# A change to a kernel

A Trainium2 kernel in raw Bass. Each change is traced through the code before it is run; then its result is given, and at the end why.

## The inputs

From the reference program:

~~~python
kernel_name = 'mk_seq_preln_d1_jaxref_r4_a0181b'
_drawn_inputs = setup_inputs
def setup_inputs(seed: int=0):
    np.random.seed(seed)
    _w = jnp.asarray
    def _L0_attn_setup():
        import jax, jax.numpy as jnp
        import numpy as np
        import math
        D_MODEL = 256
        NUM_HEADS = 16
        D_K = D_MODEL // NUM_HEADS
        THETA = 10000.0
        MAX_SEQ_LEN = 512
        B, S = (2, 512)
        def _trunc_normal(key, shape, std):
            x = jax.random.normal(key, shape, dtype=jnp.float32) * std
            return jnp.clip(x, -3.0 * std, 3.0 * std)
        def _rope(x):
            seq_len, d_k = (x.shape[-2], x.shape[-1])
            freqs = 1.0 / THETA ** (jnp.arange(0, d_k, 2, dtype=jnp.float32) / d_k)
            angles = jnp.arange(seq_len, dtype=jnp.float32)[:, None] * freqs[None, :]
            cos, sin = (jnp.cos(angles), jnp.sin(angles))
            x_even, x_odd = (x[..., 0::2], x[..., 1::2])
            x_even_rot = x_even * cos - x_odd * sin
            x_odd_rot = x_even * sin + x_odd * cos
            out = jnp.stack([x_even_rot, x_odd_rot], axis=-1)
            return out.reshape(x.shape)
        key = jax.random.key(seed)
        kx, kq, kk, kv, ko = jax.random.split(key, 5)
        std = math.sqrt(2.0 / (D_MODEL + D_MODEL))
        return {'x': jax.random.normal(kx, (B, S, D_MODEL), dtype=jnp.float32), 'Wq': _trunc_normal(kq, (D_MODEL, D_MODEL), std), 'Wk': _trunc_normal(kk, (D_MODEL, D_MODEL), std), 'Wv': _trunc_normal(kv, (D_MODEL, D_MODEL), std), 'Wo': _trunc_normal(ko, (D_MODEL, D_MODEL), std)}
    _L0_attn_in = _L0_attn_setup()
    def _L0_ffn_setup():
        import jax, jax.numpy as jnp
        import numpy as np
        B, S, D = (4, 512, 256)
        N_EXPERTS, EXPERT_SIZE = (16, 64)
        WIDTH = N_EXPERTS * EXPERT_SIZE
        key = jax.random.key(seed)
        k_x, k_w1, k_w2, k_g = jax.random.split(key, 4)
        x = jax.random.normal(k_x, (B, S, D), dtype=jnp.float32)
        w1 = jax.random.normal(k_w1, (D, WIDTH), dtype=jnp.float32) / np.sqrt(D).astype(np.float32)
        b1 = jnp.zeros((WIDTH,), dtype=jnp.float32)
        w2 = jax.random.normal(k_w2, (WIDTH, D), dtype=jnp.float32) / np.sqrt(WIDTH).astype(np.float32)
        b2 = jnp.zeros((D,), dtype=jnp.float32)
        return {'x': x, 'w1': w1, 'b1': b1, 'w2': w2, 'b2': b2}
    _L0_ffn_in = _L0_ffn_setup()
    _d = {'L0_attn_x': _L0_attn_in['x'], 'L0_attn_Wq': _L0_attn_in['Wq'], 'L0_attn_Wk': _L0_attn_in['Wk'], 'L0_attn_Wv': _L0_attn_in['Wv'], 'L0_attn_Wo': _L0_attn_in['Wo'], 'L0_ffn_w1': _L0_ffn_in['w1'], 'L0_ffn_b1': _L0_ffn_in['b1'], 'L0_ffn_w2': _L0_ffn_in['w2'], 'L0_ffn_b2': _L0_ffn_in['b2']}
    _x0 = _d['L0_attn_x']
    _d['L0_attn_x'] = jax.random.normal(jax.random.fold_in(jax.random.key(seed), 1), (4, 2048, 256), dtype=_x0.dtype)
    del _x0
    return _d
def setup_inputs(seed=0):
    import zlib
    import numpy as np
    out = dict(_drawn_inputs(seed))
    spreads = {'L0_ffn_b1': (0.0, 0.1), 'L0_ffn_b2': (0.0, 0.1)}
    factors = {}
    for name, (base, spread) in spreads.items():
        noise = np.random.default_rng([zlib.crc32(name.encode()), seed]).standard_normal(out[name].shape)
        drawn = base * np.exp(spread * noise) if base else spread * noise
        out[name] = jnp.asarray(drawn.astype(out[name].dtype))
    for name, factor in factors.items():
        out[name] = (out[name] * factor).astype(out[name].dtype)
    return out
~~~

## The kernel

This version passes the check below. Parts that the changes do not touch are left out, as marked.

~~~python
from contextlib import ExitStack
import numpy as np
import concourse.bass as bass
from concourse import mybir
ALU = mybir.AluOpType
ACT = mybir.ActivationFunctionType
AX = mybir.AxisListType
F32 = mybir.dt.float32
F16 = mybir.dt.float16
BF16 = mybir.dt.bfloat16
P = 128
B, S, D, H, F = 4, 2048, 256, 16, 1024
DK = D // H
CH = 512
NC = S // CH
TPC = CH // P
NCHUNK = B * NC
KD = D // P
KF = F // P
G = 4
NG = H // G
GC = G * DK
NIT = B * NG
EPS = 1e-5
SX = 64.0
SH = 16.0
SQK = SX * SX
# ... lines 28 to 33 stand in the diff
HALF_STEP = CHUNK_END[NC // 2 - 1] + 1
UNITS = G * NS
MASKED = -1e30
def terms(a_hi, a_lo, b_hi, b_lo):
    return ((a_hi, b_hi), (a_hi, b_lo), (a_lo, b_hi))
def stage1(nc, x, w_qkv, cos_d, sin_d, ident_d, qk_d, v_d):
    with ExitStack() as ctx:
        def sb(name, shape, dt):
            return ctx.enter_context(nc.sbuf_tensor(name, shape, dt))
        def sem(name):
            return ctx.enter_context(nc.semaphore(name))
        NW = 3 * D
        w_f = sb("s1_w_f", [P, KD, NW], F32)
        w_hi = sb("s1_w_hi", [P, KD, NW], F16)
        w_lo = sb("s1_w_lo", [P, KD, NW], F16)
        cos = sb("s1_cos", [P, S], F32)
        sin = sb("s1_sin", [P, S], F32)
        ident = sb("s1_ident", [P, P], F32)
        eps = sb("s1_eps", [P, 1], F32)
        xin = sb("s1_xin", [P, 2, TPC, D], F32)
        xn = sb("s1_xn", [P, 2, TPC, D], F32)
        stats = sb("s1_stats", [P, 2, TPC, 6], F32)
        mv = sb("s1_mv", [P, 2, TPC, 2], F32)
        std = sb("s1_std", [P, 2, TPC], F32)
        rstd = sb("s1_rstd", [P, 2, TPC], F32)
        xt_hi = sb("s1_xt_hi", [P, 2, KD, CH], F16)
        xt_lo = sb("s1_xt_lo", [P, 2, KD, CH], F16)
        rot_a = sb("s1_rot_a", [P, NG, CH], F32)
        rot_b = sb("s1_rot_b", [P, NG, CH], F32)
        r_hi = sb("s1_r_hi", [P, NG, CH], F16)
        r_lo = sb("s1_r_lo", [P, NG, CH], F16)
        vst = sb("s1_vst", [P, 2, TPC, H, 2 * DK], F32)
        ps = ctx.enter_context(nc.psum_tensor("s1_ps", [P, 8, CH], F32))
        XT_BANK, QK_BANK, V_BANK = 0, 2, 6
        const_in = sem("s1_const_in")
        whi_done, w_done, preset = sem("s1_whi_done"), sem("s1_w_done"), sem("s1_preset")
        x_in = [sem(f"s1_x_in{p}") for p in range(2)]
        stats_done, mv_done, std_done = sem("s1_stats_done"), sem("s1_mv_done"), sem("s1_std_done")
        rstd_done, xn_done = sem("s1_rstd_done"), sem("s1_xn_done")
        xt_ready, xhi_done, xlo_done = sem("s1_xt_ready"), sem("s1_xhi_done"), sem("s1_xlo_done")
        qk_ready, v_ready = sem("s1_qk_ready"), sem("s1_v_ready")
        rot_read, rotsin_done, rot_done = sem("s1_rot_read"), sem("s1_rotsin_done"), sem("s1_rot_done")
        rhi_done, rlo_done = sem("s1_rhi_done"), sem("s1_rlo_done")
        v_copied = sem("s1_v_copied")
        qk_out = [sem(f"s1_qk_out{g}") for g in range(NG)]
        v_out = [sem(f"s1_v_out{p}") for p in range(2)]
        block = ctx.enter_context(nc.Block())
        @block.sync
        def _(sp):
# ... lines 83 to 88 stand in the diff
                sp.dma_start(dst, src).then_inc(const_in, 16)
            load_x(1, 1)
            def chunks(b, last):
                for cc in range(NC):
# ... lines 93 to 119 stand in the diff
                pe.wait_ge(xn_done, n + 1)
                pe.wait_ge(xlo_done, n)
                for k in range(KD):
                    for t in range(TPC):
                        last = nc.tensor.transpose(ps[:, XT_BANK + k, t * P:(t + 1) * P],
                                                   xn[:, p, t, k * P:(k + 1) * P], ident[:])
                last.then_inc(xt_ready, 1)
            def project_qk(n, p, g):
                pe.wait_ge(rot_read, NG * n + g + 1)
                mm = [(w, xt, k) for w, xt in terms(w_hi, w_lo, xt_hi, xt_lo) for k in range(KD)]
                for q, (w, xt, k) in enumerate(mm):
                    last = nc.tensor.matmul(ps[:, QK_BANK + g], w[:, k, 2 * GC * g:2 * GC * (g + 1)], xt[:, p, k],
                                            start=q == 0, stop=q == len(mm) - 1)
                last.then_inc(qk_ready, 1)
            def project_v(n, p):
                for pair in range(2):
                    pe.wait_ge(v_copied, 2 * n + pair + 1)
                    for t in range(2):
                        mm = [(xt, w, k) for xt, w in terms(xt_hi, xt_lo, w_hi, w_lo) for k in range(KD)]
                        for q, (xt, w, k) in enumerate(mm):
                            tt = 2 * pair + t
                            last = nc.tensor.matmul(ps[:, V_BANK + pair, t * D:(t + 1) * D],
# ... lines 142 to 155 left out
            pe.wait_ge(const_in, 64)
# ... lines 157 to 159 left out
                chunks(b, False)
            chunks(B - 1, True)
        @block.vector
        def _(dve):
            def statistics(n, p, use):
# ... lines 165 to 179 stand in the diff
                last.then_inc(xn_done, 1)
            def split_xt(n, p):
                dve.wait_ge(xhi_done, n + 1)
                for k in range(KD):
                    last = nc.vector.tensor_tensor(xt_lo[:, p, k], ps[:, XT_BANK + k], xt_hi[:, p, k], ALU.subtract)
                last.then_inc(xlo_done, 1)
            def rope(n, cc, g):
                tok = slice(cc * CH, (cc + 1) * CH)
                dve.wait_ge(qk_ready, NG * n + g + 1)
                dve.wait_ge(rlo_done, NG * n + g + 1)
# ... lines 190 to 192 left out
            def split_rot(n, g):
                dve.wait_ge(rhi_done, NG * n + g + 1)
                nc.vector.tensor_tensor(r_lo[:, g], rot_a[:, g], r_hi[:, g], ALU.subtract).then_inc(rlo_done, 1)
            def chunks(b, last):
                for cc in range(NC):
                    n, p = NC * b + cc, cc % 2
                    more = not (last and cc == NC - 1)
                    if more:
                        statistics(n + 1, 1 - p, (2 * b + (cc + 1) // 2))
                        dve.wait_ge(stats_done, TPC * (n + 2))
                    rope(n, cc, 0)
                    if more:
                        normalize(n + 1, 1 - p)
# ... lines 206 to 212 left out
                    split_rot(n, 2)
                    split_rot(n, 3)
            dve.sem_inc(rot_read, NG)
            dve.sem_inc(rlo_done, NG)
            nc.vector.memset(eps[:], EPS / SX ** 2).then_inc(preset, 1)
# ... lines 218 to 224 stand in the diff
                                           SX, w_hi[:].rearrange("p k n -> p (k n)"), ALU.mult, ALU.subtract
                                           ).then_inc(w_done, 1)
            with dve.Fori(0, B - 1) as b:
                chunks(b, False)
            chunks(B - 1, True)
        @block.gpsimd
        def _(pool):
            pool.wait_ge(const_in, 64)
            with pool.Fori(0, B) as b:
                for cc in range(NC):
                    for g in range(NG):
                        u = NG * (NC * b + cc) + g
                        tok = slice(cc * CH, (cc + 1) * CH)
                        pool.wait_ge(rot_read, u + 1 + NG)
# ... lines 239 to 242 left out
        def _(act):
# ... lines 244 to 246 left out
                                     ).then_inc(std_done, 1)
            def hi_xt(n, p):
                act.wait_ge(xt_ready, n + 1)
                for k in range(KD):
                    last = nc.scalar.copy(xt_hi[:, p, k], ps[:, XT_BANK + k])
# ... lines 252 to 262 stand in the diff
            def chunks(b, last):
                for cc in range(NC):
                    n, p = NC * b + cc, cc % 2
                    more = not (last and cc == NC - 1)
                    if more:
# ... lines 268 to 271 left out
                    for g in range(1, NG):
                        hi_rot(n, b, g)
                    for pair in range(2):
                        stage_v(n, b, cc, pair)
            act.sem_inc(v_copied, 2)
            act.wait_ge(preset, 2)
            std_of(0, 0)
            hi_xt(0, 0)
            act.wait_ge(const_in, 64)
# ... lines 281 to 284 left out
def stage2(nc, ident_d, mask_d, qk_d, v_d, att_d):
    with ExitStack() as ctx:
        def sb(name, shape, dt):
            return ctx.enter_context(nc.sbuf_tensor(name, shape, dt))
        def sem(name):
# ... lines 290 to 298 stand in the diff
        qmax = sb("s2_qmax", [P, 2, G * 8], F32)
        nrow = sb("s2_nrow", [G * 8, 2, P], F16)
        prob = sb("s2_prob", [P, 2, G, CH], F32)
        o_sb = sb("s2_o", [P, 2, CH], F32)
        ot = sb("s2_ot", [P, 2, CH // 32, 32], F32)
        rsum = sb("s2_rsum", [P, 2, CH // 32], F32)
        yt = sb("s2_yt", [P, 2, CH // 32, 32], F32)
        y_sb = sb("s2_y", [P, 2, CH], F32)
        y_hi = sb("s2_y_hi", [P, 2, CH], F16)
# ... lines 308 to 313 stand in the diff
        a_in = [sem(f"s2_a_in{p}") for p in range(2)]
        m_ready, m_read = sem("s2_m_ready"), sem("s2_m_read")
        qmax_done = sem("s2_qmax_done")
        rows_in = [sem(f"s2_rows_in{h}") for h in range(2)]
        s_ready, p_done = sem("s2_s_ready"), sem("s2_p_done")
        pv_done, o_copied = sem("s2_pv_done"), sem("s2_o_copied")
        ot_done, rsum_done, yt_done = sem("s2_ot_done"), sem("s2_rsum_done"), sem("s2_yt_done")
        y_done, yhi_done, ylo_done = sem("s2_y_done"), sem("s2_yhi_done"), sem("s2_ylo_done")
        y_out = [sem(f"s2_y_out{p}") for p in range(2)]
# ... lines 323 to 327 left out
        def rows_use(i, half):
            s = (ROWS1_STEP, ROWS2_STEP)[half]
            return M_BEFORE + i * M_ITER + G * (s + 1) + (half == 0)
# ... lines 331 to 335 left out
        def rows_bank(half):
            s = (ROWS1_STEP, ROWS2_STEP)[half]
            return bank_of(G * (s + 1) + (half == 0))
# ... lines 339 to 342 left out
        def qtile(s):
            c, kb = STEPS[s]
            return TPC * c + kb // (c + 1), kb % (c + 1)
        block = ctx.enter_context(nc.Block())
# ... lines 347 to 369 stand in the diff
                for hl, src in ((1, y_lo), (0, y_hi)):
                    dst = att_d[hl, bass.ds(i, 1), :, c * CH:(c + 1) * CH].rearrange("a p t -> (a p) t")
                    sp.dma_start(dst, src[:, c % 2]).then_inc(y_out[c % 2], 16)
            def iteration(i, p, first=False, last=False, load2=True):
                if load2:
                    sp.wait_ge(m_ready, M_BEFORE + i * M_ITER)
                    load_m(i + 2, p)
                rows(i, p, 1, second_rows_use(i, last))
                if not first:
                    store(i - 1, NC - 1)
                if not last:
                    if not first:
                        sp.wait_ge(pv_done, NS * i + 2)
                    load_a(i + 1, 1 - p)
                store(i, 0)
                if not last:
# ... lines 386 to 396 stand in the diff
            with sp.Fori(1, NIT - 3, 2) as i:
                iteration(i, 1)
                iteration(i + 1, 0)
            iteration(NIT - 3, 1)
            iteration(NIT - 2, 0, load2=False)
            iteration(NIT - 1, 1, last=True, load2=False)
            store(NIT - 1, NC - 1)
            for p in range(2):
                sp.wait_ge(y_out[p], 16 * 2 * NIT * NC // 2)
        @block.tensor
        def _(pe):
            def max_tile(p, s, j, use, bank):
                qt, kc = qtile(s)
                w = min(CH, (qt + 1) * P - kc * CH)
# ... lines 411 to 418 stand in the diff
            def max_rows(half, use, bank, qmax_count):
                pe.wait_ge(qmax_done, qmax_count)
                pe.wait_ge(m_read, use + 1)
                nc.tensor.transpose(ps[0:G * 8, bank, 0:P], qmax[:, half, :], const_f[:, 0]).then_inc(m_ready, 1)
            def score_tile(i, p, s, j):
# ... lines 424 to 434 stand in the diff
                last.then_inc(s_ready, 1)
            def pv_step(i, p, s):
                c, kb = STEPS[s]
                q0 = max(0, kb - TPC * c) * P
                if kb == 0:
                    pe.wait_ge(o_copied, NC * i + c)
                pe.wait_ge(p_done, ST * i + G * s + G + G)
                for j in range(G):
                    last = nc.tensor.matmul(ps[32 * j:32 * j + 32, O_BANK, q0:CH], v[:, p, kb, j, :],
# ... lines 444 to 450 stand in the diff
                        pe.wait_ge(rows_in[1], 16 * G * (i + 1))
                    for j in range(G):
                        score_tile(i, p, s, j)
                        if not last:
                            if s == 0 and j == 0:
                                pe.wait_ge(m_in[1 - p], 128 * (use + (1 if p else 0) + 1))
# ... lines 457 to 459 left out
                    elif not first:
# ... lines 461 to 466 left out
            pe.wait_ge(const_in, 32)
            pe.wait_ge(const_done, 1)
            pe.wait_ge(m_in[0], 128)
            for s in range(NS):
                for j in range(G):
                    use = G * s + j + (s > ROWS1_STEP)
                    max_tile(0, s, j, use, M_BANK + use % NM)
                if s == ROWS1_STEP:
                    use = G * (s + 1)
                    max_rows(0, use, M_BANK + use % NM, 1)
            iteration(0, 0, 0, first=True)
            with pe.Fori(0, NIT // 2 - 1) as u:
                iteration(2 * u + 1, 1, u)
                iteration(2 * u + 2, 0, u + 1)
            iteration(NIT - 1, 1, NIT // 2 - 1, last=True)
            pv_step(NIT - 1, 1, NS - 1)
        @block.vector
        def _(dve):
            def max_of_tile(s, j, use, bank, first=False):
                qt, kc = qtile(s)
                w = min(CH, (qt + 1) * P - kc * CH)
                dve.wait_ge(m_ready, use + 1)
                nc.vector.tensor_reduce(part[:, qt // 8, j, qt % 8, kc:kc + 1], ps[:, bank, 0:w], AX.X, ALU.max
                                        ).then_inc(m_read, 1)
            def max_of_half(half, read):
                dve.wait_ge(m_read, read)
                nc.vector.tensor_reduce(qmax[:, half, :], part[:, half].rearrange("p j q k -> p (j q) k"), AX.X, ALU.max
                                        ).then_inc(qmax_done, 1)
            def rows_out(i, half, use, bank):
                dve.wait_ge(m_ready, use + 1)
                dve.wait_ge(rows_in[half], 16 * G * i)
                nc.vector.tensor_scalar(nrow[:, half, :], ps[0:G * 8, bank, 0:P], -1.0 / SQK, None, ALU.mult
                                        ).then_inc(m_read, 1)
            def turn(i, c):
# ... lines 501 to 503 left out
                nc.vector.reciprocal(rsum[:, c % 2, :], ot[:, c % 2, :, DK]).then_inc(rsum_done, 1)
            def turn_back(i, c):
                dve.wait_ge(yt_done, NC * i + c + 1)
                nc.vector.transpose(y_sb[:, c % 2], yt[:, c % 2].rearrange("p b r -> p (b r)")).then_inc(y_done, 1)
            def iteration(i, p, first=False, last=False):
                for s in range(NS):
# ... lines 510 to 514 left out
                    if s == ROWS2_STEP:
                        rows_out(i, 1, second_rows_use(i, last), second_rows_bank(last))
                        if not first:
                            turn(i - 1, NC - 1)
                    if s == 3 and not first:
# ... lines 520 to 522 left out
                    if s == ROWS1_STEP and not last:
                        rows_out(i + 1, 0, rows_use(i, 0), rows_bank(0))
                    for c in range(NC - 1):
                        if s == CHUNK_END[c] + 3:
                            turn(i, c)
# ... lines 528 to 538 stand in the diff
                    max_of_tile(s, j, use, M_BANK + use % NM)
                if s == HALF_STEP:
                    max_of_half(0, NM + G * HALF_STEP)
                if s == ROWS1_STEP:
                    use = G * (s + 1)
                    rows_out(0, 0, use, M_BANK + use % NM)
            iteration(0, 0, first=True)
            with dve.Fori(0, NIT // 2 - 1) as u:
                iteration(2 * u + 1, 1)
                iteration(2 * u + 2, 0)
            iteration(NIT - 1, 1, last=True)
            turn(NIT - 1, NC - 1)
            turn_back(NIT - 1, NC - 1)
        @block.scalar
        def _(act):
# ... lines 554 to 557 left out
            def y_split(i, c):
                act.wait_ge(y_done, NC * i + c + 1)
                act.wait_ge(y_out[c % 2], 32 * (2 * i + c // 2))
                nc.scalar.copy(y_hi[:, c % 2], y_sb[:, c % 2]).then_inc(yhi_done, 1)
            def iteration(i, first=False):
                for s in range(NS):
                    c, kb = STEPS[s]
                    q0 = max(0, kb - TPC * c) * P
                    act.wait_ge(pv_done, NS * i + s + 1)
                    for j in range(G):
                        act.wait_ge(s_ready, ST * i + G * s + j + 1)
                        nc.scalar.activation(prob[:, s % 2, j, q0:CH], ps[:, S_BANK + j, q0:CH], ACT.Exp,
                                             scale=1.0 / (SQK * DK ** 0.5)).then_inc(p_done, 1)
                    if s == 0 and not first:
                        copy_o(i - 1, NC - 1)
                    if s == 5 and not first:
# ... lines 574 to 579 left out
            act.sem_inc(p_done, G)
            iteration(0, first=True)
            with act.Fori(0, NIT // 2 - 1) as u:
                iteration(2 * u + 1)
                iteration(2 * u + 2)
            iteration(NIT - 1)
            copy_o(NIT - 1, NC - 1)
# ... lines 587 to 592 stand in the diff
                for c in range(NC):
                    pool.wait_ge(rsum_done, NC * i + c + 1)
                    nc.gpsimd.tensor_tensor(yt[:, c % 2], ot[:, c % 2],
                                            rsum[:, c % 2, :].unsqueeze(2).to_broadcast([P, CH // 32, 32]), ALU.mult
                                            ).then_inc(yt_done, 1)
                    pool.wait_ge(yhi_done, NC * i + c + 1)
                    nc.gpsimd.tensor_tensor(y_lo[:, c % 2], y_sb[:, c % 2], y_hi[:, c % 2], ALU.subtract).then_inc(ylo_done, 1)
def stage3(nc, x, att_d, wo, w1, b1, w2, b2, ident_d, out):
    with ExitStack() as ctx:
        def sb(name, shape, dt):
            return ctx.enter_context(nc.sbuf_tensor(name, shape, dt))
        def sem(name):
            return ctx.enter_context(nc.semaphore(name))
# ... lines 606 to 608 left out
        wo_hi, wo_lo = sb("s3_wo_hi", [P, KD, D], F16), sb("s3_wo_lo", [P, KD, D], F16)
        w1_hi, w1_lo = sb("s3_w1_hi", [P, KD, F], F16), sb("s3_w1_lo", [P, KD, F], F16)
        w2_hi, w2_lo = sb("s3_w2_hi", [P, KF, D], F16), sb("s3_w2_lo", [P, KF, D], F16)
# ... lines 612 to 616 left out
        xin = sb("s3_xin", [P, 2, TPC, D], F32)
        att_hi, att_lo = sb("s3_att_hi", [P, 2, KD, CH], F16), sb("s3_att_lo", [P, 2, KD, CH], F16)
        x2 = sb("s3_x2", [P, 2, TPC, D], F32)
        x2b = sb("s3_x2b", [P, 2, TPC, D], F32)
        xn = sb("s3_xn", [P, 2, TPC, D], F32)
        stats = sb("s3_stats", [P, 2, TPC, 6], F32)
        mv = sb("s3_mv", [P, 2, TPC, 2], F32)
        std = sb("s3_std", [P, 2, TPC], F32)
        rstd = sb("s3_rstd", [P, 2, TPC], F32)
        xt_hi, xt_lo = sb("s3_xt_hi", [P, 2, KD, CH], F16), sb("s3_xt_lo", [P, 2, KD, CH], F16)
        h_f = sb("s3_h_f", [P, 2, CH], F32)
        h_hi, h_lo = sb("s3_h_hi", [P, 2, KF, CH], F16), sb("s3_h_lo", [P, 2, KF, CH], F16)
        y = sb("s3_y", [P, 2, TPC, D], F32)
        ps = ctx.enter_context(nc.psum_tensor("s3_ps", [P, 8, CH], F32))
        A_BANK, XT_BANK, H_BANK, Y_BANK = 0, 2, 4, 6
        w_in, whi_done, w_done, preset = sem("s3_w_in"), sem("s3_whi_done"), sem("s3_w_done"), sem("s3_preset")
        x_in = [sem(f"s3_x_in{p}") for p in range(2)]
        att_in = [sem(f"s3_att_in{p}") for p in range(2)]
        a_ready, x2_done, x2b_done = sem("s3_a_ready"), sem("s3_x2_done"), sem("s3_x2b_done")
        stats_done, mv_done, std_done = sem("s3_stats_done"), sem("s3_mv_done"), sem("s3_std_done")
        rstd_done, xn_done = sem("s3_rstd_done"), sem("s3_xn_done")
        xt_ready, xhi_done, xlo_done = sem("s3_xt_ready"), sem("s3_xhi_done"), sem("s3_xlo_done")
        h_ready, h_done, hhi_done, hlo_done = sem("s3_h_ready"), sem("s3_h_done"), sem("s3_hhi_done"), sem("s3_hlo_done")
        y_ready, y_done = sem("s3_y_ready"), sem("s3_y_done")
        y_out = [sem(f"s3_y_out{p}") for p in range(2)]
        NPAIR = NCHUNK // 2
        block = ctx.enter_context(nc.Block())
        @block.sync
        def _(sp):
            def load_x(n, p):
                sp.dma_start(xin[:, p], x[bass.ds(n * CH, CH), :].rearrange("(t p) d -> p t d", p=P)
                             ).then_inc(x_in[p], 16)
            def load_att(b, cc, p):
                for dst, hl in ((att_hi, 0), (att_lo, 1)):
                    for g in range(NG):
                        src = att_d[hl, bass.ds(NG * b + g, 1), :, cc * CH:(cc + 1) * CH].rearrange(
                            "a (j r) t -> (a j) r t", r=2 * DK)[:, 0:DK, :]
                        sp.dma_start(dst[GC * (g % 2):GC * (g % 2 + 1), p, g // 2, :], src).then_inc(att_in[p], 16)
            def step(b, cc, last):
                n, p = NC * b + cc, cc % 2
                if not (last and cc >= NC - 2):
                    sp.wait_ge(x2_done, 2 * (n + 1) + 2)
                    load_x(n + 2, p)
                    if cc + 2 < NC:
                        load_att(b, cc + 2, p)
# ... lines 662 to 668 stand in the diff
            load_att(0, 0, 0)
            sp.dma_start(wo_f[:], wo.rearrange("(k p) n -> p k n", p=P)).then_inc(w_in, 16)
            sp.dma_start(ident[:], ident_d).then_inc(w_in, 16)
            sp.dma_start(w1_f[:], w1.rearrange("(k p) n -> p k n", p=P)).then_inc(w_in, 16)
            sp.dma_start(w2_f[:], w2.rearrange("(k p) n -> p k n", p=P)).then_inc(w_in, 16)
            sp.dma_start(b1_in[:], b1).then_inc(w_in, 16)
            sp.dma_start(b2_all[:], b2.rearrange("(a d) -> a d", a=1).to_broadcast([P, D])).then_inc(w_in, 16)
            load_x(1, 1)
            load_att(0, 1, 1)
            with sp.Fori(0, B - 1) as b:
                for cc in range(NC):
                    step(b, cc, False)
# ... lines 681 to 687 stand in the diff
                pe.wait_ge(att_in[p], 16 * 2 * NG * (use + 1))
                for pair in range(2):
                    pe.wait_ge(x2_done, 2 * n + pair + 1)
                    for t in range(2):
                        tt = 2 * pair + t
                        mm = [(a, w, k) for a, w in terms(att_hi, att_lo, wo_hi, wo_lo) for k in range(KD)]
                        for q, (a, w, k) in enumerate(mm):
                            last = nc.tensor.matmul(ps[:, A_BANK + pair, t * D:(t + 1) * D],
# ... lines 696 to 698 left out
            def transposes(n, p):
                pe.wait_ge(xn_done, n + 1)
                pe.wait_ge(xlo_done, n)
                for k in range(KD):
                    for t in range(TPC):
                        last = nc.tensor.transpose(ps[:, XT_BANK + k, t * P:(t + 1) * P],
                                                   xn[:, p, t, k * P:(k + 1) * P], ident[:])
                last.then_inc(xt_ready, 1)
            def ffn1(n, p):
                pe.wait_ge(xlo_done, n + 1)
                for f in range(KF):
                    pe.wait_ge(h_done, KF * n + f + 1)
                    mm = [(w, a, k) for w, a in terms(w1_hi, w1_lo, xt_hi, xt_lo) for k in range(KD)]
                    for q, (w, a, k) in enumerate(mm):
                        last = nc.tensor.matmul(ps[:, H_BANK + f % 2], w[:, k, f * P:(f + 1) * P], a[:, p, k],
                                                start=q == 0, stop=q == len(mm) - 1)
                    last.then_inc(h_ready, 1)
# ... lines 716 to 722 stand in the diff
                        for q, (a, w, k) in enumerate(mm):
                            last = nc.tensor.matmul(ps[:, Y_BANK + pair, t * D:(t + 1) * D],
                                                    a[:, p, k, tt * P:(tt + 1) * P], w[:, k],
                                                    start=q == 0, stop=q == len(mm) - 1)
                    last.then_inc(y_ready, 1)
# ... lines 728 to 738 left out
            with pe.Fori(0, NPAIR - 1) as u:
                step(2 * u, 0, u)
                step(2 * u + 1, 1, u + 1)
            step(NCHUNK - 2, 0, NPAIR - 1)
            step(NCHUNK - 1, 1, 0, last=True)
        @block.vector
        def _(dve):
            def residual(n, p, use):
# ... lines 747 to 753 stand in the diff
                                                   ALU.mult, ALU.add).then_inc(x2_done, 1)
            def statistics(n, p):
                dve.wait_ge(x2_done, 2 * (n + 1) + 2)
                for t in range(TPC):
                    nc.vector.bn_stats(stats[:, p, t, :], x2[:, p, t, :]).then_inc(stats_done, 1)
            def normalize(n, p):
                for t in range(TPC):
                    last = nc.vector.bn_aggr(mv[:, p, t, :], stats[:, p, t, :])
                last.then_inc(mv_done, 1)
                dve.wait_ge(std_done, n + 1)
                nc.vector.reciprocal(rstd[:, p, :], std[:, p, :]).then_inc(rstd_done, 1)
                dve.wait_ge(rstd_done, n + 1)
                for t in range(TPC):
                    last = nc.vector.tensor_scalar(xn[:, p, t, :], x2[:, p, t, :], mv[:, p, t, 0:1],
                                                   rstd[:, p, t:t + 1], ALU.subtract, ALU.mult)
                last.then_inc(xn_done, 1)
# ... lines 770 to 774 left out
            def split_h(n, p, f):
                dve.wait_ge(h_done, KF * n + f + 1 + 2)
                nc.vector.tensor_copy(h_hi[:, p, f], h_f[:, f % 2]).then_inc(hhi_done, 1)
                dve.wait_ge(hhi_done, KF * n + f + 1)
                nc.vector.tensor_tensor(h_lo[:, p, f], h_f[:, f % 2], h_hi[:, p, f], ALU.subtract).then_inc(hlo_done, 1)
# ... lines 780 to 787 stand in the diff
                                                   ALU.mult, ALU.add).then_inc(y_done, 1)
            def step(n, p, use, next_use, last=False):
                if not last:
                    residual(n + 1, 1 - p, next_use)
                split_h(n, p, 0)
                if not last:
                    statistics(n + 1, 1 - p)
                    dve.wait_ge(stats_done, TPC * (n + 2))
                split_h(n, p, 1)
                if not last:
                    normalize(n + 1, 1 - p)
                for f in range(2, KF):
                    split_h(n, p, f)
# ... lines 801 to 806 stand in the diff
            dve.wait_ge(w_in, 96)
            nc.vector.tensor_scalar(b1_s[:], b1_in[:], SH, None, ALU.mult).then_inc(preset, 1)
            for q, (f, hi, lo) in enumerate(((wo_f, wo_hi, wo_lo), (w1_f, w1_hi, w1_lo), (w2_f, w2_hi, w2_lo))):
                dve.wait_ge(whi_done, q + 1)
# ... lines 811 to 814 left out
            dve.wait_ge(stats_done, TPC)
            normalize(0, 0)
            split_xt(0, 0)
            with dve.Fori(0, NPAIR - 1) as u:
                step(2 * u, 0, u, u)
                step(2 * u + 1, 1, u, u + 1)
            step(NCHUNK - 2, 0, NPAIR - 1, NPAIR - 1)
            step(NCHUNK - 1, 1, NPAIR - 1, 0, last=True)
        @block.scalar
        def _(act):
# ... lines 825 to 828 left out
            def hi_xt(n, p):
                act.wait_ge(xt_ready, n + 1)
# ... lines 831 to 833 left out
            def relu(n, f):
                act.wait_ge(h_ready, KF * n + f + 1)
                act.wait_ge(hlo_done, KF * n + f + 1)
                nc.scalar.activation(h_f[:, f % 2], ps[:, H_BANK + f % 2], ACT.Relu, bias=b1_s[:, f:f + 1],
                                     scale=SH / SQK).then_inc(h_done, 1)
# ... lines 839 to 847 left out
            act.sem_inc(h_done, 2)
            act.wait_ge(preset, 2)
# ... lines 850 to 854 left out
            with act.Fori(0, NPAIR - 1) as u:
                step(2 * u, 0)
                step(2 * u + 1, 1)
            step(NCHUNK - 2, 0)
            step(NCHUNK - 1, 1, last=True)
        @block.gpsimd
        def _(pool):
# ... lines 862 to 868 stand in the diff
            pool.wait_ge(w_in, 96)
            add_b2(0, 0)
            add_b2(1, 1)
            with pool.Fori(1, NPAIR) as u:
# ... lines 873 to 880 stand in the diff
    stage3(nc, x, att_d, wo, w1, b1, w2, b2, ident_d, out)
def shape_constants():
    freqs = (1.0 / np.float32(10000.0) ** (np.arange(0, DK, 2, dtype=np.float32) / np.float32(DK))).astype(np.float32)
    angles = freqs[(np.arange(P) % DK) // 2][:, None] * np.arange(S, dtype=np.float32)[None, :]
# ... lines 885 to 890 left out
def kernel(L0_attn_x, L0_attn_Wq, L0_attn_Wk, L0_attn_Wv, L0_attn_Wo, L0_ffn_w1, L0_ffn_b1, L0_ffn_w2, L0_ffn_b2):
# ... lines 892 to 895 left out
    for g in range(NG):
        cols += [wq[:, GC * g:GC * (g + 1)], wk[:, GC * g:GC * (g + 1)]]
    arrays = {
        "x": np.asarray(L0_attn_x).reshape(B * S, D),
# ... lines 900 to 907 left out
    args = [nc.dram_tensor(name, a.shape, mybir.dt.from_np(a.dtype), kind="ExternalInput").ap()
            for name, a in arrays.items()]
    out = nc.dram_tensor("out", (B * S, D), F32, kind="ExternalOutput").ap()
    layer(nc, *args, out)
    r = run_bass_kernel_spmd(nc, [arrays], core_ids=[0])
    return r.results[0]["out"].reshape(B, S, D)
~~~

## The check

Each version is built for the chip and then run in the instruction-level simulator with its race detector on. The run must end, and the outputs must be finite and agree with the reference within bounds. A version can fail by a data race, a semaphore race, a deadlock, NaN or inf, wrong values, a read of memory that it has not written, or a refusal by the build. The simulator fills memory that was never written with NaN and refuses most reads of bytes that still belong to an earlier tile. The race detector takes semaphore waits and drains, with what follows from them, as order. Queue order serves between TensorE's matmuls and transposes, except in the row-tile case below; on another engine it does not order a compute instruction's write after an earlier compute instruction's read, whatever the distance. It also counts as data races, when nothing orders them, two engines on one PSUM bank and 32-partition quadrant, reads included; two matmuls from different row tiles of one tiling mode into one bank and quadrant; and two Pool instructions in which different Q7 cores both read or both write the same 16 partitions, the cores being counted from each operand's start partition. A wait on an engine's compute instruction covers its earlier compute instructions. Most reads of SBUF or PSUM bytes last written under another tensor's name are refused, padding included.

## Change 1, to the kernel above

~~~diff
--- before.py
+++ after.py
@@ -28,6 +28,8 @@
 ROLE_ROWS = 3 * DK
 MAXROW = ROLE_ROWS
 HROWS = 64
+MROWS = 32 * (G - 1) + DK
+AROWS = HROWS + MAXROW + 1
 STEPS = [(c, kb) for c in range(NC) for kb in range(TPC * (c + 1))]
 NS = len(STEPS)
 CHUNK_END = [max(s for s in range(NS) if STEPS[s][0] == c) for c in range(NC)]
@@ -83,6 +85,10 @@
             def load_x(n, p):
                 sp.dma_start(xin[:, p], x[bass.ds(n * CH, CH), :].rearrange("(t p) d -> p t d", p=P)
                              ).then_inc(x_in[p], 16)
+            for g in range(NG):
+                sp.sem_inc(qk_out[g], 32)
+            for p in range(2):
+                sp.sem_inc(v_out[p], 16)
             load_x(0, 0)
             for dst, src in ((ident[:], ident_d), (w_f[:], w_qkv.rearrange("(k p) n -> p k n", p=P)),
                              (cos[:], cos_d), (sin[:], sin_d)):
@@ -93,27 +99,24 @@
                     n = NC * b + cc
                     for g in range(NG):
                         sp.wait_ge(rlo_done, NG * (n + 1) + g + 1)
-                        for qk, lo_roles, hi_roles in ((0, (1,), (0, 2)), (1, (2,), (0, 1))):
-                            for src, roles in ((r_hi, hi_roles), (r_lo, lo_roles)):
-                                for r in roles:
-                                    dst = qk_d[bass.ds(NG * b + g, 1), qk, :, DK * r:DK * (r + 1),
-                                               cc * CH:(cc + 1) * CH].rearrange("a j d t -> (a j) d t")
-                                    sp.dma_start(dst, src[GC * qk:GC * (qk + 1), g, :]).then_inc(qk_out[g], 16)
+                        for hl, src in ((1, r_lo), (0, r_hi)):
+                            dst = qk_d[bass.ds(NG * b + g, 1), :, hl, :, cc * CH:(cc + 1) * CH].rearrange(
+                                "a q r t -> (a q) r t")
+                            sp.dma_start(dst, src[:, g, :]).then_inc(qk_out[g], 16)
                         if g == 0 and not (last and cc >= NC - 2):
                             sp.wait_ge(xn_done, n + 1)
                             load_x(n + 2, cc % 2)
                     sp.wait_ge(v_copied, 2 * (n + 1) + 2)
-                    for g in range(NG):
-                        dst = v_d[bass.ds(NG * b + g, 1), :, TPC * cc:TPC * (cc + 1), :].rearrange("a p t n -> (a p) t n")
-                        src = vst[:, cc % 2, :, G * g:G * (g + 1), :].rearrange("p t j e -> p t (j e)")
-                        sp.dma_start(dst, src).then_inc(v_out[cc % 2], 16)
+                    dst = v_d[:, TPC * cc:TPC * (cc + 1), bass.ds(NG * b, NG), :].rearrange("p t g n -> p t (g n)")
+                    src = vst[:, cc % 2].rearrange("p t h e -> p t (h e)")
+                    sp.dma_start(dst, src).then_inc(v_out[cc % 2], 16)
             with sp.Fori(0, B - 1) as b:
                 chunks(b, False)
             chunks(B - 1, True)
             for g in range(NG):
-                sp.wait_ge(qk_out[g], 96 * NCHUNK)
+                sp.wait_ge(qk_out[g], 32 * (NCHUNK + 1))
             for p in range(2):
-                sp.wait_ge(v_out[p], 16 * NG * NCHUNK // 2)
+                sp.wait_ge(v_out[p], 16 * (NCHUNK // 2 + 1))
         @block.tensor
         def _(pe):
             def transposes(n, p):
@@ -165,15 +168,15 @@
                 dve.wait_ge(x_in[p], 16 * (use + 1))
                 for t in range(TPC):
                     nc.vector.bn_stats(stats[:, p, t, :], xin[:, p, t, :]).then_inc(stats_done, 1)
-            def normalize(n, p, first=False):
+            def normalize(n, p):
                 for t in range(TPC):
                     last = nc.vector.bn_aggr(mv[:, p, t, :], stats[:, p, t, :])
                 last.then_inc(mv_done, 1)
                 dve.wait_ge(std_done, n + 1)
                 nc.vector.reciprocal(rstd[:, p, :], std[:, p, :]).then_inc(rstd_done, 1)
                 dve.wait_ge(rstd_done, n + 1)
-                if not first:
-                    dve.wait_ge(xt_ready, n - 1)
+                if not isinstance(n, int) or n > 1:
+                    dve.wait_ge(xt_ready, n)
                 for t in range(TPC):
                     last = nc.vector.tensor_scalar(xn[:, p, t, :], xin[:, p, t, :], mv[:, p, t, 0:1],
                                                    rstd[:, p, t:t + 1], ALU.subtract, ALU.mult)
@@ -218,7 +221,7 @@
             nc.vector.memset(vst[:], 1.0 / SX).then_inc(preset, 1)
             statistics(0, 0, 0)
             dve.wait_ge(stats_done, TPC)
-            normalize(0, 0, first=True)
+            normalize(0, 0)
             split_xt(0, 0)
             dve.wait_ge(whi_done, 1)
             nc.vector.scalar_tensor_tensor(w_lo[:].rearrange("p k n -> p (k n)"), w_f[:].rearrange("p k n -> p (k n)"),
@@ -252,11 +255,11 @@
                 last.then_inc(xhi_done, 1)
             def hi_rot(n, b, g):
                 act.wait_ge(rot_done, NG * n + g + 1)
-                act.wait_ge(qk_out[g], 96 * n)
+                act.wait_ge(qk_out[g], 32 * (n + 1))
                 nc.scalar.copy(r_hi[:, g], rot_a[:, g]).then_inc(rhi_done, 1)
             def stage_v(n, b, cc, pair):
                 act.wait_ge(v_ready, 2 * n + pair + 1)
-                act.wait_ge(v_out[cc % 2], 16 * NG * (2 * b + cc // 2))
+                act.wait_ge(v_out[cc % 2], 16 * (2 * b + cc // 2 + 1))
                 nc.scalar.activation(vst[:, cc % 2, 2 * pair:2 * pair + 2, :, 0:DK],
                                      ps[:, V_BANK + pair].rearrange("p (t h e) -> p t h e", t=2, e=DK),
                                      ACT.Copy, scale=1.0 / SQK).then_inc(v_copied, 1)
@@ -290,9 +293,9 @@
             return ctx.enter_context(nc.semaphore(name))
         const_f = sb("s2_const_f", [P, 3, P], F32)
         const_b = sb("s2_const_b", [P, 3, P], BF16)
-        mq = sb("s2_mq", [P, 2, S], F16)
+        mq = sb("s2_mq", [P, 2, G, S], F16)
         mk = sb("s2_mk", [P, 2, S], F16)
-        aq = sb("s2_aq", [P, 2, G // 2, S], F16)
+        aq = sb("s2_aq", [P, 2, G, S], F16)
         ak = sb("s2_ak", [P, 2, G // 2, S], F16)
         v = sb("s2_v", [P, 2, S // P, G, 2 * DK], F32)
         part = sb("s2_part", [P, 2, G, 8, NC], F32)
@@ -308,6 +311,7 @@
         y_lo = sb("s2_y_lo", [P, 2, CH], F16)
         ps = ctx.enter_context(nc.psum_tensor("s2_ps", [P, 8, CH], F32))
         M_BANK, NM, S_BANK, O_BANK = 0, 3, 3, 7
+        A_DMAS = 2 * 3 * 2 + 1
         identb, mask_qk, mask_kq = const_b[:, 0], const_b[:, 1], const_b[:, 2]
         const_in, const_done, preset = sem("s2_const_in"), sem("s2_const_done"), sem("s2_preset")
         m_in = [sem(f"s2_m_in{p}") for p in range(2)]
@@ -347,23 +351,26 @@
         @block.sync
         def _(sp):
             def load_m(i, p):
-                for dst, qk in ((mq, 0), (mk, 1)):
-                    for j in range(G):
-                        sp.dma_start(dst[32 * j:32 * j + DK, p, :],
-                                     qk_d[bass.ds(i, 1), qk, j, 0:DK, :].rearrange("a r t -> (a r) t")
-                                     ).then_inc(m_in[p], 16)
+                for j in range(G):
+                    rows = slice(32 * j, 32 * j + DK)
+                    for qk, dst in ((0, mq[rows, p, j]), (1, mk[rows, p])):
+                        src = qk_d[bass.ds(i, 1), qk, 0, DK * j:DK * (j + 1), :].rearrange("a r t -> (a r) t")
+                        sp.dma_start(dst, src).then_inc(m_in[p], 16)
             def load_a(i, p):
-                for dst, qk in ((aq, 0), (ak, 1)):
-                    for jj in range(2):
-                        src = qk_d[bass.ds(i, 1), qk].rearrange("a (jp jj) r t -> (a jj) r jp t", jj=2)
-                        sp.dma_start(dst[HROWS * jj:HROWS * jj + ROLE_ROWS, p], src[jj]).then_inc(a_in[p], 16)
+                for qk, roles in ((0, (0, 1, 0)), (1, (0, 0, 1))):
+                    for r, hl in enumerate(roles):
+                        for jj in range(2):
+                            rows = slice(HROWS * jj + DK * r, HROWS * jj + DK * (r + 1))
+                            dst = ak[rows, p] if qk else aq[rows, p, jj:G:2]
+                            src = qk_d[bass.ds(i, 1), qk, hl].rearrange("a (jp jj r) t -> (a jj) r jp t", jj=2, r=DK)
+                            sp.dma_start(dst, src[jj]).then_inc(a_in[p], 16)
                 sp.dma_start(v[:, p].rearrange("p k j e -> p k (j e)"),
-                             v_d[bass.ds(i, 1)].rearrange("a p k n -> (a p) k n")).then_inc(a_in[p], 16)
+                             v_d[:, :, bass.ds(i, 1), :].rearrange("p k a n -> p k (a n)")).then_inc(a_in[p], 16)
             def rows(i, p, half, use):
                 sp.wait_ge(m_read, NM + use + 1)
                 for j in range(G):
                     row = HROWS * (j % 2) + MAXROW
-                    sp.dma_start(aq[row:row + 1, p, j // 2, half * S // 2:(half + 1) * S // 2],
+                    sp.dma_start(aq[row:row + 1, p, j, half * S // 2:(half + 1) * S // 2],
                                  nrow[8 * j:8 * j + 8, half, :]).then_inc(rows_in[half], 16)
             def store(i, c):
                 sp.wait_ge(ylo_done, NC * i + c + 1 + 2)
@@ -386,11 +393,12 @@
                     rows(i + 1, 1 - p, 0, rows_use(i, 0))
                 store(i, 1)
                 store(i, 2)
+            sp.wait_ge(preset, 3)
             load_m(0, 0)
             sp.dma_start(const_f[:, 0], ident_d).then_inc(const_in, 16)
             sp.dma_start(const_f[:, 1:3], mask_d.rearrange("m p n -> p m n")).then_inc(const_in, 16)
             load_m(1, 1)
-            sp.wait_ge(preset, 2)
+            sp.wait_ge(preset, 6)
             load_a(0, 0)
             rows(0, 0, 0, M_BEFORE - 1)
             iteration(0, 0, first=True)
@@ -411,8 +419,8 @@
                 diagonal = kc == qt // TPC
                 out = ps[:, bank, 0:w]
                 pe.wait_ge(m_read, use + 1)
-                last = nc.tensor.matmul(out, mq[32 * j:32 * j + DK, p, qt * P:(qt + 1) * P],
-                                        mk[32 * j:32 * j + DK, p, kc * CH:kc * CH + w], start=True, stop=not diagonal)
+                last = nc.tensor.matmul(out, mq[0:MROWS, p, j, qt * P:(qt + 1) * P],
+                                        mk[0:MROWS, p, kc * CH:kc * CH + w], start=True, stop=not diagonal)
                 if diagonal:
                     last = nc.tensor.matmul(ps[:, bank, w - P:w], identb, mask_qk, start=False, stop=True)
                 last.then_inc(m_ready, 1)
@@ -424,11 +432,10 @@
                 c, kb = STEPS[s]
                 q0 = max(0, kb - TPC * c) * P
                 diagonal = kb >= TPC * c
-                base = HROWS * (j % 2)
                 pe.wait_ge(p_done, ST * i + G * s + j + 1)
                 last = nc.tensor.matmul(ps[:, S_BANK + j, q0:CH],
-                                        ak[base:base + MAXROW + 1, p, j // 2, kb * P:(kb + 1) * P],
-                                        aq[base:base + MAXROW + 1, p, j // 2, c * CH + q0:(c + 1) * CH],
+                                        ak[0:AROWS, p, j // 2, kb * P:(kb + 1) * P],
+                                        aq[0:AROWS, p, j, c * CH + q0:(c + 1) * CH],
                                         start=True, stop=not diagonal)
                 if diagonal:
                     last = nc.tensor.matmul(ps[:, S_BANK + j, q0:q0 + P], identb, mask_kq, start=False, stop=True)
@@ -444,7 +451,7 @@
                                             prob[:, s % 2, j, q0:CH], start=kb == 0, stop=kb == TPC * (c + 1) - 1)
                 last.then_inc(pv_done, 1)
             def iteration(i, p, use, first=False, last=False):
-                pe.wait_ge(a_in[p], 80 * (use + 1))
+                pe.wait_ge(a_in[p], A_DMAS * 16 * (use + 1))
                 pe.wait_ge(rows_in[0], 16 * G * (i + 1))
                 for s in range(NS):
                     if s == HALF_STEP:
@@ -528,11 +535,13 @@
                         if s == CHUNK_END[c] + 5:
                             turn_back(i, c)
             dve.sem_inc(m_read, NM)
+            for p in range(2):
+                nc.vector.memset(mq[:, p], 0.0).then_inc(preset, 1)
+            nc.vector.memset(mk[:], 0.0).then_inc(preset, 1)
             nc.vector.memset(part[:], -3e38).then_inc(preset, 1)
-            nc.vector.memset(ak[:], SQK).then_inc(preset, 1)
             dve.wait_ge(const_in, 32)
             nc.vector.tensor_copy(const_b[:], const_f[:]).then_inc(const_done, 1)
-            dve.wait_ge(preset, 2)
+            dve.wait_ge(preset, 4)
             for s in range(NS):
                 for j in range(G):
                     use = G * s + j + (s > ROWS1_STEP)
@@ -587,6 +596,8 @@
             y_split(NIT - 1, NC - 1)
         @block.gpsimd
         def _(pool):
+            nc.gpsimd.memset(aq[:], 0.0).then_inc(preset, 1)
+            nc.gpsimd.memset(ak[:], SQK).then_inc(preset, 1)
             pool.sem_inc(pv_done, 2)
             pool.sem_inc(ylo_done, 2)
             with pool.Fori(0, NIT) as i:
@@ -662,7 +673,7 @@
                     else:
                         load_att(b + 1, cc + 2 - NC, p)
                 for pair in range(2):
-                    sp.wait_ge(y_done, 2 * n + pair + 1)
+                    sp.wait_ge(y_done, 2 * n + pair + 1 + 2)
                     sp.dma_start(out[bass.ds(n * CH + pair * 2 * P, 2 * P), :].rearrange("(t p) d -> p t d", p=P),
                                  y[:, p, 2 * pair:2 * pair + 2]).then_inc(y_out[p], 16)
             load_x(0, 0)
@@ -681,7 +692,7 @@
             for cc in range(NC):
                 step(B - 1, cc, True)
             for p in range(2):
-                sp.wait_ge(y_out[p], 16 * 2 * NPAIR)
+                sp.wait_ge(y_out[p], 32 * (NPAIR + 1))
         @block.tensor
         def _(pe):
             def project(n, p, use):
@@ -716,7 +727,7 @@
             def ffn2(n, p):
                 pe.wait_ge(hlo_done, KF * (n + 1) + 2)
                 for pair in range(2):
-                    pe.wait_ge(y_done, 2 * n)
+                    pe.wait_ge(y_done, 2 * n + pair + 1)
                     for t in range(2):
                         tt = 2 * pair + t
                         mm = [(a, w, k) for k in range(KF) for a, w in terms(h_hi, h_lo, w2_hi, w2_lo)]
@@ -747,7 +758,7 @@
                 dve.wait_ge(x_in[p], 16 * (use + 1))
                 for pair in range(2):
                     dve.wait_ge(a_ready, 2 * n + pair + 1)
-                    dve.wait_ge(x2b_done, 2 * use)
+                    dve.wait_ge(x2b_done, n + 1)
                     nc.vector.scalar_tensor_tensor(x2[:, p, 2 * pair:2 * pair + 2].rearrange("p t d -> p (t d)"),
                                                    ps[:, A_BANK + pair], 1.0 / SQK,
                                                    xin[:, p, 2 * pair:2 * pair + 2].rearrange("p t d -> p (t d)"),
@@ -780,8 +791,8 @@
             def output(n, p, use):
                 for pair in range(2):
                     dve.wait_ge(y_ready, 2 * n + pair + 1)
-                    dve.wait_ge(x2b_done, n + 1)
-                    dve.wait_ge(y_out[p], 32 * use)
+                    dve.wait_ge(x2b_done, n + 1 + 2)
+                    dve.wait_ge(y_out[p], 32 * (use + 1))
                     nc.vector.scalar_tensor_tensor(y[:, p, 2 * pair:2 * pair + 2].rearrange("p t d -> p (t d)"),
                                                    ps[:, Y_BANK + pair], 1.0 / (SH * SX),
                                                    x2b[:, p, 2 * pair:2 * pair + 2].rearrange("p t d -> p (t d)"),
@@ -801,6 +812,10 @@
                 if not last:
                     split_xt(n + 1, 1 - p)
                 output(n, p, use)
+            dve.sem_inc(x2b_done, 2)
+            dve.sem_inc(y_done, 2)
+            for p in range(2):
+                dve.sem_inc(y_out[p], 32)
             dve.sem_inc(x2_done, 2)
             dve.sem_inc(hlo_done, 2)
             nc.vector.memset(eps[:], EPS / SX ** 2).then_inc(preset, 1)
@@ -862,7 +877,7 @@
             def add_b2(n, p):
                 pool.wait_ge(x2_done, 2 * (n + 1) + 2)
                 if not isinstance(n, int) or n > 1:
-                    pool.wait_ge(y_done, 2 * (n - 1))
+                    pool.wait_ge(y_done, 2 * n)
                 for t in range(TPC):
                     last = nc.gpsimd.tensor_tensor(x2b[:, p, t], x2[:, p, t], b2_all[:], ALU.add)
                 last.then_inc(x2b_done, 1)
@@ -873,8 +888,8 @@
                 add_b2(2 * u, 0)
                 add_b2(2 * u + 1, 1)
 def layer(nc, x, wqkv, wo, w1, b1, w2, b2, cos_d, sin_d, ident_d, mask_d, out):
-    qk_d = nc.dram_tensor("qk_scratch", (NIT, 2, G, ROLE_ROWS, S), F16, kind="Internal").ap()
-    v_d = nc.dram_tensor("v_scratch", (NIT, P, S // P, G * 2 * DK), F32, kind="Internal").ap()
+    qk_d = nc.dram_tensor("qk_scratch", (NIT, 2, 2, GC, S), F16, kind="Internal").ap()
+    v_d = nc.dram_tensor("v_scratch", (P, S // P, NIT, G * 2 * DK), F32, kind="Internal").ap()
     att_d = nc.dram_tensor("att_scratch", (2, NIT, P, S), F16, kind="Internal").ap()
     stage1(nc, x, wqkv, cos_d, sin_d, ident_d, qk_d, v_d)
     stage2(nc, ident_d, mask_d, qk_d, v_d, att_d)
~~~

### Trace

1. The diff in order:
 - Constants `MROWS` = 32·3+16 = 112 and `AROWS` = 64+48+1 = 113.
 - Stage 1 SP: `sem_inc` of 32 on each `qk_out[g]` and 16 on each `v_out[p]`; two q/k stores per (n, g) and one v store per chunk; new end waits.
 - Stage 1 DVE: `normalize` waits `xt_ready` for `n`. ACT: waits on `qk_out` and `v_out` shift.
 - Stage 2: `mq` and `aq` gain a G axis; `load_m`, `load_a` and `rows` change; max and score matmuls contract from partition 0.
 - Stage 2 presets: DVE memsets `mq[:, 0]`, `mq[:, 1]`, `mk` and `part`; Pool memsets `aq` and `ak`. All six increment `preset`. SP waits 3, then 6; DVE waits 4.
 - Stage 3: `y_done`, `x2b_done` and `y_out` start at 2, 2 and 32, with shifted waits.
 - `qk_d` and `v_d` get new shapes.

2. Stage 1 q/k path. Do counts match? ACT waits `qk_out[g]` at `32 * (n + 1)`. For n=0 that is 32, the preset alone, since the first store follows `rlo_done`, which follows this copy. For n=1 it is 64: preset plus two DMAs. The last, n=15, needs 512, and the end wait is 32·17 = 544. Each wait asks for the whole total possible at that point, so no partial DMA increments can meet it. The destination `(a q) r t` is [2,64,512], 128 rows against the 128 partitions of `r_hi[:, g]`, q in 0–63 and k in 64–127. The old store also paired a [4,16,512] view with [64,512].

3. Stage 1 v path. Parity 0 at b=0, cc=0 waits 16 (preset); cc=2 waits 32 (preset plus one DMA). The end wait is 16·9 for eight stores plus the preset. `v_d[:, 4cc.., NG*b.., :]` folds to [128,4,512], matching `vst[:, cc % 2]` as [128,4,512], with head h = 4g+j in both. Closed by those shapes.

 The Trainium skill's DMA rules say that a DMA's semaphore must be 0 at its first DMA use. `qk_out` stands at 32 by then, and so does stage 3's `y_out`. The waits remain multiples of 16 and count full totals; whether a build check objects is not shown. This stays a residual risk.

4. `normalize(n)` waiting `xt_ready >= n`: can it lock? In chunk n DVE calls `normalize(n + 1, ...)` and needs n+1 transposes, that is transposes(n). `rope(n, cc, 0)` stands before it and waits for `qk_ready` of chunk n, whose matmuls read transposed data of chunk n. The wait is already met, and it covers the older reader of `xn[:, 1 - p]`, transposes(n-1). `normalize(0, 0)` skips it by the `isinstance` test.

5. Stage 2 max matmul. `mq[0:112, p, j]` holds head j in rows 32j..32j+15 and zeros elsewhere; `mk[0:112, p]` holds four heads with zeros between. The sum is head j's product, provided the memsets land before the loads.

 Score matmul: `aq[0:113, p, j]` has roles in 64·(j%2)..+47, the row maximum at +48 and zeros elsewhere. The other head's `ak` rows are multiplied by zero. Roles (0,1,0) for q and (0,0,1) for k reproduce the old hi/lo placement. `A_DMAS` = 13: twelve role DMAs and v. `load_m` still makes 8 DMAs, 128 counts. Space rises by 24+16 KiB, to about 144 KiB in stage 2.

6. What does stage 2's `sp.wait_ge(preset, 3)` cover? Its evident targets are DVE's first three memsets: `mq[:, p]` twice and `mk[:]`. The same semaphore is raised by another engine: `nc.gpsimd.memset(aq[:], 0.0).then_inc(preset, 1)` and `nc.gpsimd.memset(ak[:], SQK).then_inc(preset, 1)`. Pool does these first, with no wait before them.

 Value 3 can therefore arise from {mq0, mq1, mk}, {mq0, mq1, aq}, {mq0, aq, ak}, or {mq0, mq1, mk} with others following. No printed line orders Pool's increments after DVE's. The wait names no definite set.

7. Is the ambiguity harmless? After the wait SP issues `load_m(0, 0)`, which writes `mq[rows, 0, j]` and `mk[rows, 0]`, and then `load_m(1, 1)`. If the count is {mq0, mq1, aq}, `mk` may still be under memset, so the DMA and the memset write the same bytes unordered.

 A rough size count: at one element per cycle DVE has 8192+8192+4096 elements per partition at 0.96 GHz, ending near 8.5, 17.1 and 21.3 µs. Pool's `aq` has 16384; at a similar one per cycle and 1.2 GHz it ends near 13.7 µs. The third increment would then be mq1 at about 17 µs, with `mk` still four microseconds away. The bad order is thus plausible on an ordinary schedule, and a late memset would also wipe loaded k rows.

8. `dve.wait_ge(preset, 4)` has the same fault: it is meant for DVE's four memsets, including `part`, yet aq, ak, mq0 and mq1 could meet it. `sp.wait_ge(preset, 6)` is sound, because it takes all six increments that exist. It comes after `load_m(1, 1)`, too late for the first loads.

9. Stage 3 briefly. `ffn2` at n, pair 1 waits `y_done >= 2n+2`: preset 2 plus 2n outputs, so pair 1 of chunk n-1 has left its bank. `add_b2(n)` waits 2n, outputs through n-2, the last reader of `x2b[:, p]`. `residual` waits `x2b_done >= n+1`, adds through n-2. `output` waits `n + 1 + 2`, which is add n done. `y_out` at 32·(use+1) counts the preset plus `use` pairs of stores. The SP waits carry the matching +2. These close.

10. Weighing: stage 1 and stage 3 counts hold. Stage 2's `preset`, raised by both DVE and Pool and waited for at 3 and at 4 below its total of 6, can be met by different increments on any schedule. The unordered writes to `mk` and `mq` are its consequence and come after the wait itself. The forecast is a semaphore race at that wait, with a data race on `mk` as the nearest alternative.

Verdict before the run: it fails with a semaphore race (chance of passing: 4 in 100).

### Result

The version failed with a semaphore race.

~~~text
SemaphoreRace: SP (I-1953) waits for semaphore $130 s2_preset >= 3, which can be met by Pool (I-12295) (incremented it to 1), Pool (I-12296) (incremented it to 2), DVE (I-7765) (incremented it to 3) and also by DVE (I-7765) (incremented it to 3), DVE (I-7766) (incremented it to 4), DVE (I-7767) (incremented it to 5), DVE (I-7768) (incremented it to 6): on hardware the wait may pass after either.
~~~

## Trying a fix

Step 6 found it. SP (I-1953) waits `s2_preset >= 3`; Pool (I-12295, I-12296) plus DVE (I-7765) can supply 3 before `mk` is cleared. Step 8's `dve.wait_ge(preset, 4)` shares the slip. Pool's two memsets need their own semaphore, awaited before `load_a(0, 0)`.

~~~diff
--- before.py
+++ after.py
@@ -315,4 +315,5 @@
         identb, mask_qk, mask_kq = const_b[:, 0], const_b[:, 1], const_b[:, 2]
         const_in, const_done, preset = sem("s2_const_in"), sem("s2_const_done"), sem("s2_preset")
+        a_preset = sem("s2_a_preset")
         m_in = [sem(f"s2_m_in{p}") for p in range(2)]
         a_in = [sem(f"s2_a_in{p}") for p in range(2)]
@@ -399,5 +400,5 @@
             sp.dma_start(const_f[:, 1:3], mask_d.rearrange("m p n -> p m n")).then_inc(const_in, 16)
             load_m(1, 1)
-            sp.wait_ge(preset, 6)
+            sp.wait_ge(a_preset, 2)
             load_a(0, 0)
             rows(0, 0, 0, M_BEFORE - 1)
@@ -597,6 +598,6 @@
         @block.gpsimd
         def _(pool):
-            nc.gpsimd.memset(aq[:], 0.0).then_inc(preset, 1)
-            nc.gpsimd.memset(ak[:], SQK).then_inc(preset, 1)
+            nc.gpsimd.memset(aq[:], 0.0).then_inc(a_preset, 1)
+            nc.gpsimd.memset(ak[:], SQK).then_inc(a_preset, 1)
             pool.sem_inc(pv_done, 2)
             pool.sem_inc(ylo_done, 2)
~~~

Only DVE now raises `preset`: 3 means both `mq` memsets and `mk`, and 4 adds `part`. `a_preset` at 2 covers `aq` and `ak` before their first DMA. One more semaphore and no SBUF bytes are added. The counts of steps 2 to 5 and 9 hold on recounting. What remains is a fault the first message hid, such as the raised DMA semaphores or the new access patterns; a pass is likely. Chance of passing: 84 in 100.

The patched version passed the check.

The pass confirms, for build and simulator only since the patched version was not run on a chip, that the count of 3 is now definite. The patch cures the fault: `preset` has DVE's four increments, `a_preset` Pool's two. It gives up no part of the change and adds no order beyond what the waits for 3 and 4 were meant to give; SP merely no longer awaits `part` before `load_a(0, 0)`. The printed lines show no further place to mend. No hunk was tested alone.

## Why change 1 failed

Where each increment adds 1, as on `preset`, a wait below a semaphore's total is sound only if each increment it leaves out is ordered after the wait, or after the increments it counts. That is a rule of the check's race detector, and it decides the wait for 3: with Pool on the same semaphore it failed, while with DVE alone `part` follows the three memsets counted. Before the change DVE alone raised `preset`, twice, and SP and DVE each waited for the full 2; `mq` and `mk` had no memset to order.

A chip would be exposed too. The Trainium skill's architecture page says engines run in parallel and synchronise only through semaphores, so a late memset can wipe loaded `mq` or `mk` rows. The damage to the outputs was not run.

The trace in hindsight. The forecast was right. Step 6 decided it, by finding that value 3 names no definite set. Step 7's "The third increment would then be mq1 at about 17 µs" is an estimate from element counts. The message names another of step 6's sets, with both Pool increments and DVE's first, which leaves `mq[:, 1]` open as well as `mk`; it gives no times. Step 8's `dve.wait_ge(preset, 4)` was not reported on its own. The patched version keeps that line, sound now that DVE alone raises `preset`. The pass settles for build and simulator, not for the chip, step 3's doubt about DMA semaphores that already stand above 0.

To carry over. When a change moves some memsets to another engine but keeps one semaphore, list every increment by engine. A wait below the total, with no order between the engines, does not prove that all the memsets it was meant for are done: here 3 proves only the first of DVE's.
